# Layer-0 batch schedule: slot table re-timed and the backward segment-max scan moved into the preceding period

A Trainium2 kernel in raw Bass, reviewed for correctness before it was run.

## The reference

~~~python
import numpy as np
import jax
import jax.numpy as jnp
def _softmax(x, axis=-1):
    return jax.nn.softmax(x, axis=axis)
def _gelu(x):
    return jax.nn.gelu(x, approximate=True)
def _silu(x):
    return jax.nn.silu(x)
def _sigmoid(x):
    return jax.nn.sigmoid(x)
def _layernorm(x, axis=-1, eps=1e-05):
    m = jnp.mean(x, axis=axis, keepdims=True)
    v = jnp.var(x, axis=axis, keepdims=True)
    return (x - m) / jnp.sqrt(v + eps)
def _scatter_add(tgt, idx, src, axis=0):
    return tgt.at[idx].add(src)
def _segment_sum(src, seg, n):
    return jax.ops.segment_sum(src, seg, n)
kernel_name = 'mk_gnn_resnorm_d2_gnn_r32_a4d7d7'
def setup_inputs(seed: int=0):
    np.random.seed(seed)
    _w = jnp.asarray
    def _rec_inputs():
        import jax
        import jax.numpy as jnp
        _gk = jax.random.key(seed)
        x = -0.0003713 + 1 * jax.random.normal(jax.random.fold_in(_gk, 1), (3125, 256), jnp.float32)
        _s = jax.random.randint(jax.random.fold_in(_gk, 2), (25000,), 0, 3125, jnp.int32)
        _d = jax.random.randint(jax.random.fold_in(_gk, 3), (25000,), 0, 3125, jnp.int32)
        _loop = jnp.arange(3125, dtype=jnp.int32)
        src = jnp.concatenate([_s, _d, _loop])
        dst = jnp.concatenate([_d, _s, _loop])
        _o = jnp.argsort(dst, stable=True)
        src = src[_o]
        dst = dst[_o]
        edge_attr_3 = -1.09012e-05 + 0.99985 * jax.random.normal(jax.random.fold_in(_gk, 11), (53125, 3), jnp.float32)
        return (x, src, dst, edge_attr_3)
    x, src, dst, edge_attr_3 = _rec_inputs()
    def _L0_gnn_setup():
        import jax, jax.numpy as jnp
        import numpy as np
        N = 50000
        E = 25000
        F_DIM = 256
        H = 4
        C = 64
        SLOPE = 0.2
        def gat_layer(x, src, dst, W, a_src, a_dst, bias, heads, out_ch):
            n = x.shape[0]
            xW = (x @ W).reshape(n, heads, out_ch)
            alpha_s = jnp.sum(xW * a_src, axis=-1)
            alpha_d = jnp.sum(xW * a_dst, axis=-1)
            e = jax.nn.leaky_relu(alpha_s[src] + alpha_d[dst], SLOPE)
            m = jax.ops.segment_max(e, dst, num_segments=n)
            w = jnp.exp(e - m[dst])
            z = jax.ops.segment_sum(w, dst, num_segments=n)
            alpha = w / z[dst]
            out = jax.ops.segment_sum(xW[src] * alpha[:, :, None], dst, num_segments=n)
            return out.reshape(n, heads * out_ch) + bias
        key = jax.random.key(seed)
        ks = jax.random.split(key, 11)
        s = 0.05
        return {'x': jax.random.normal(ks[0], (N, F_DIM), jnp.float32), 'edge_index': jax.random.randint(ks[1], (2, E), 0, N), 'W1': jax.random.normal(ks[2], (F_DIM, H * C), jnp.float32) * s, 'a_src1': jax.random.normal(ks[3], (H, C), jnp.float32) * s, 'a_dst1': jax.random.normal(ks[4], (H, C), jnp.float32) * s, 'b1': jnp.zeros((H * C,), jnp.float32), 'W2': jax.random.normal(ks[5], (H * C, F_DIM), jnp.float32) * s, 'a_src2': jax.random.normal(ks[6], (1, F_DIM), jnp.float32) * s, 'a_dst2': jax.random.normal(ks[7], (1, F_DIM), jnp.float32) * s, 'b2': jnp.zeros((F_DIM,), jnp.float32)}
    _L0_gnn_all = _L0_gnn_setup()
    _L0_gnn_in = {k: v for k, v in _L0_gnn_all.items() if k in ('W1', 'a_src1', 'a_dst1', 'b1', 'W2', 'a_src2', 'a_dst2', 'b2')}
    del _L0_gnn_all
    def _L1_gnn_setup():
        import jax, jax.numpy as jnp
        import numpy as np
        N = 50000
        E = 12500
        IN = 256
        H = 8
        D = 32
        EF = 3
        key = jax.random.key(seed)
        ks = jax.random.split(key, 8)
        x = jax.random.normal(ks[0], (N, IN), dtype=jnp.float32)
        edge_index = jax.random.randint(ks[1], (2, E), 0, N, dtype=jnp.int64)
        edge_attr = jax.random.normal(ks[2], (E, EF), dtype=jnp.float32)
        W = jax.random.normal(ks[3], (H * D, IN), dtype=jnp.float32) * np.float32(np.sqrt(2.0 / (IN + H * D)))
        a_src = jax.random.normal(ks[4], (H, D), dtype=jnp.float32) * np.float32(np.sqrt(2.0 / (H + D)))
        a_dst = jax.random.normal(ks[5], (H, D), dtype=jnp.float32) * np.float32(np.sqrt(2.0 / (H + D)))
        edge_W = jax.random.normal(ks[6], (H * D, EF), dtype=jnp.float32) * np.float32(np.sqrt(2.0 / (EF + H * D)))
        edge_b = jnp.zeros((H * D,), dtype=jnp.float32)
        bias = jnp.zeros((H * D,), dtype=jnp.float32)
        return {'x': x, 'W': W, 'a_src': a_src, 'a_dst': a_dst, 'edge_W': edge_W, 'edge_b': edge_b, 'bias': bias, 'edge_attr': edge_attr, 'edge_index': edge_index}
    _L1_gnn_all = _L1_gnn_setup()
    _L1_gnn_in = {k: v for k, v in _L1_gnn_all.items() if k in ('W', 'a_src', 'a_dst', 'edge_W', 'edge_b', 'bias')}
    del _L1_gnn_all
    return {'x': x, 'src': src, 'dst': dst, 'edge_attr_3': edge_attr_3, 'L0_gnn_W1': _L0_gnn_in['W1'], 'L0_gnn_a_src1': _L0_gnn_in['a_src1'], 'L0_gnn_a_dst1': _L0_gnn_in['a_dst1'], 'L0_gnn_b1': _L0_gnn_in['b1'], 'L0_gnn_W2': _L0_gnn_in['W2'], 'L0_gnn_a_src2': _L0_gnn_in['a_src2'], 'L0_gnn_a_dst2': _L0_gnn_in['a_dst2'], 'L0_gnn_b2': _L0_gnn_in['b2'], 'L1_gnn_W': _L1_gnn_in['W'], 'L1_gnn_a_src': _L1_gnn_in['a_src'], 'L1_gnn_a_dst': _L1_gnn_in['a_dst'], 'L1_gnn_edge_W': _L1_gnn_in['edge_W'], 'L1_gnn_edge_b': _L1_gnn_in['edge_b'], 'L1_gnn_bias': _L1_gnn_in['bias']}
def reference(x, src, dst, edge_attr_3, L0_gnn_W1, L0_gnn_a_src1, L0_gnn_a_dst1, L0_gnn_b1, L0_gnn_W2, L0_gnn_a_src2, L0_gnn_a_dst2, L0_gnn_b2, L1_gnn_W, L1_gnn_a_src, L1_gnn_a_dst, L1_gnn_edge_W, L1_gnn_edge_b, L1_gnn_bias):
    import jax
    import jax.numpy as jnp
    def _L0_gnn_ref(x, edge_index, W1, a_src1, a_dst1, b1, W2, a_src2, a_dst2, b2):
        import jax, jax.numpy as jnp
        import numpy as np
        N = 50000
        E = 25000
        F_DIM = 256
        H = 4
        C = 64
        SLOPE = 0.2
        def gat_layer(x, src, dst, W, a_src, a_dst, bias, heads, out_ch):
            n = x.shape[0]
            xW = (x @ W).reshape(n, heads, out_ch)
            alpha_s = jnp.sum(xW * a_src, axis=-1)
            alpha_d = jnp.sum(xW * a_dst, axis=-1)
            e = jax.nn.leaky_relu(alpha_s[src] + alpha_d[dst], SLOPE)
            m = jax.ops.segment_max(e, dst, num_segments=n)
            w = jnp.exp(e - m[dst])
            z = jax.ops.segment_sum(w, dst, num_segments=n)
            alpha = w / z[dst]
            out = jax.ops.segment_sum(xW[src] * alpha[:, :, None], dst, num_segments=n)
            return out.reshape(n, heads * out_ch) + bias
        loop = jnp.arange(N)
        src = jnp.concatenate([edge_index[0], loop])
        dst = jnp.concatenate([edge_index[1], loop])
        h = jax.nn.elu(gat_layer(x, src, dst, W1, a_src1, a_dst1, b1, H, C))
        return gat_layer(h, src, dst, W2, a_src2, a_dst2, b2, 1, F_DIM)
    def _L1_gnn_ref(x, W, a_src, a_dst, edge_W, edge_b, bias, edge_attr, edge_index):
        import jax, jax.numpy as jnp
        import numpy as np
        N = 50000
        E = 12500
        IN = 256
        H = 8
        D = 32
        EF = 3
        n = x.shape[0]
        h = (x @ W.T).reshape(n, H, D)
        src, dst = (edge_index[0], edge_index[1])
        h_src = h[src]
        h_dst = h[dst]
        alpha = jnp.einsum('ehd,hd->eh', h_src, a_src) + jnp.einsum('ehd,hd->eh', h_dst, a_dst)
        enc = jax.nn.relu(edge_attr @ edge_W.T + edge_b).reshape(-1, H, D)
        alpha = alpha + jnp.sum(enc * h_dst, axis=-1)
        alpha = jnp.where(alpha >= 0, alpha, 0.2 * alpha)
        amax = jax.ops.segment_max(alpha, dst, num_segments=n)
        ex = jnp.exp(alpha - amax[dst])
        denom = jax.ops.segment_sum(ex, dst, num_segments=n)
        attn = ex / jnp.maximum(denom[dst], 1e-10)
        out = jax.ops.segment_sum(h_src * attn[..., None], dst, num_segments=n)
        return out.reshape(n, H * D) + bias
    edge_index = jnp.stack([src, dst])
    x = _layernorm(x + _L0_gnn_ref(x, edge_index, L0_gnn_W1, L0_gnn_a_src1, L0_gnn_a_dst1, L0_gnn_b1, L0_gnn_W2, L0_gnn_a_src2, L0_gnn_a_dst2, L0_gnn_b2), axis=-1)
    x = _layernorm(x + _L1_gnn_ref(x, L1_gnn_W, L1_gnn_a_src, L1_gnn_a_dst, L1_gnn_edge_W, L1_gnn_edge_b, L1_gnn_bias, edge_attr_3, edge_index), axis=-1)
    return x
_drawn_inputs = setup_inputs
def setup_inputs(seed=0):
    import zlib
    import numpy as np
    out = dict(_drawn_inputs(seed))
    spreads = {'L0_gnn_b1': (0.0, 0.1),
     'L0_gnn_b2': (0.0, 0.1),
     'L1_gnn_edge_b': (0.0, 0.1),
     'L1_gnn_bias': (0.0, 0.1)}
    factors = {'L0_gnn_a_src1': 2.816, 'L0_gnn_a_dst1': 8.0, 'L0_gnn_a_src2': 8.0, 'L0_gnn_a_dst2': 31.93}
    for name, (base, spread) in spreads.items():
        noise = np.random.default_rng([zlib.crc32(name.encode()), seed]).standard_normal(out[name].shape)
        drawn = base * np.exp(spread * noise) if base else spread * noise
        out[name] = jnp.asarray(drawn.astype(out[name].dtype))
    for name, factor in factors.items():
        out[name] = (out[name] * factor).astype(out[name].dtype)
    return out
~~~

## The kernel before

This version passed the check below.

Parts that the change does not touch are left out, as marked.

~~~python
from contextlib import ExitStack
import concourse.bass as bass
from concourse import mybir
F32 = mybir.dt.float32
I32 = mybir.dt.int32
BF16 = mybir.dt.bfloat16
ALU = mybir.AluOpType
ACT = mybir.ActivationFunctionType
AX = mybir.AxisListType
P = 128
N = 3125
D = 256
E = 53125
BLOCKS = -(-N // P)
FULL = N // P
REST = N - FULL * P
TILES = -(-E // P)
SLOTS = TILES + BLOCKS - 1
B = 11
K = SLOTS // B
BPAD = 12
Q = SLOTS // 4
BIG = 1.0e30
FAR = 200000.0
RING = 3
EPS = 1e-5
SLOPE = 0.2
SEED = 4
GATHERS = ((0, 4), (4, 8), (8, B))
FACES = ((0, 2), (2, 4), (4, 6), (6, 8), (8, 10), (10, B))
G = len(FACES)
assert SLOTS == B * K and SLOTS == 4 * Q and Q <= P
HEADS = (4, 1, 8)
CH = tuple(D // h for h in HEADS)
COLS = (CH[0] + 2, CH[1] + 2, CH[2] + 1)
VALS = tuple(h * c for h, c in zip(HEADS, COLS))
ROW = tuple(v + h for v, h in zip(VALS, HEADS))
VMAX, RMAX = max(VALS), max(ROW)
SELF = (True, True, False)
META = tuple(h + 3 for h in HEADS)
EARLY = (1, 1, 4)
HOTS = ((0, 6), (6, B))
OWNER = ("AVAAVAAVAAV", "VAAAAAAAAAA", "VAVAPAPAPAP")
OWN = tuple({e: tuple(s for s in range(B) if o[s] == e) for e in "VAP"} for o in OWNER)
LEAD = (3, 2, 2)
TROW = 8
XPART = 4
PAIRS = (BLOCKS + 1) // 2
READY = (range(0, 8), range(8, 14), range(14, 20), range(20, BLOCKS))
NR = len(READY)
BIASED = 11
LATE = B // 2
FIRST = 3
SOON = 17
CLEARED = ((0, 6), (6, B), (B, 18), (18, BLOCKS))
AHEAD = 11
PEN_F, PEN_B, PEN_L, PEN_R, START = range(5)
AT = (
    dict(tops2=1, links=3, finish=5, mask=6, scores=7, tops=10, hot=4, load=5,
         link=5, exp=7, weights=8, hotT=(3, 4), copy=8,
         endsT=2, cols=4, weightsT=7, hotP=(1, 2), adst=6, scoresT=9),
    dict(tops2=0, links=1, finish=5, mask=6, scores=7, tops=10, hot=3, load=8,
         link=2, exp=7, weights=7, hotT=(0, 1), copy=7,
         endsT=1, cols=4, weightsT=7, hotP=(0, 1), adst=5, scoresT=8),
    dict(links=2, finish=5, mask=10, scores=5, tops=10, hot=7, load=7,
         link=3, exp=6, weights=8, hotT=(2, 6), copy=9,
         endsT=1, cols=4, weightsT=7, hotP=(1, 5), adst=3, scoresT=8),
)
def faces(k):
    if k == 0:
        late = ((6, 0), (7, 1), (8, 2), (9, 3), (10, 4), (10, 5))
        return [(i, 2, i) for i in range(G)] + [(p, 3, i) for p, i in late]
    return [(p, k + 3, i) for i, p in enumerate((0, 2, 4, 6, 8, 9))] if k + 3 < K else []
class Batch:
    def __init__(self, j, u):
        self.j, self.u = (j + u // RING), u % RING
        self.k = self.j * RING + self.u
    def after(self, n):
        return Batch(self.j, self.u + n)
def gat_kernel(nc, x, src, dst, edge_attr, w1, as1, ad1, b1, w2, as2, ad2, b2, w3, as3, ad3, edge_w, edge_b, b3, out):
    ctx = ExitStack()
    with ctx:
        def sb(name, shape, dt=F32):
            return ctx.enter_context(nc.sbuf_tensor(name, shape, dt))
        def dram(name, shape, dt=F32):
            return nc.dram_tensor(name, shape, dt, kind="Internal").ap()
        def sem(name):
            return ctx.enter_context(nc.semaphore(name))
        dst_pad = dram("dst_pad", (TILES * P,), I32)
        src_pad = dram("src_pad", (TILES * P,), I32)
        attr_pad = dram("attr_pad", (TILES * P * 3,))
        flags_d = dram("flags_d", (SLOTS, 5 * P))
        chain_d = dram("chain_d", (2, SLOTS))
        carry_d = dram("carry_d", (SLOTS, 2, P))
        attrT_d = dram("attrT_d", (9, SLOTS * P), BF16)
        loc_d = dram("loc_d", (SLOTS * P,), BF16)
        table = [dram(f"table{l}", (BLOCKS * P, ROW[l])) for l in range(3)]
        nodes = sb("nodes", [P, BLOCKS, D])
        sums = sb("sums", [P, BLOCKS * VMAX])
        late = sb("late", [P, (BLOCKS * 3 * D + RING * B * P) // 2])
        rows = sb("rows", [P, RING, B, RMAX])
        onehot = sb("onehot", [P, RING, B, P])
        onehotT = sb("onehotT", [P, RING, B * P], BF16)
        locb = sb("locb", [P, RING, B * P], BF16)
        flags = sb("flags", [8 * B, RING, 5, P])
        chain = sb("chain", [1, RING, 8 * (2 * B + 1)])
        carry = sb("carry", [2, RING, P])
        index_all = sb("index_all", [P, SLOTS], I32)
        blk = sb("blk", [1, K * BPAD], I32)
        ntab = sb("ntab", [P, BLOCKS, 16])
        dtab = sb("dtab", [P, BLOCKS, 8])
        dtab3 = sb("dtab3", [P, BLOCKS, 3, 8], BF16)
        score = sb("score", [P, 2, 8 * B])
        adsum = sb("adsum", [P, 8 * B])
        scoreT = sb("scoreT", [8 * B, 2, P])
        top = sb("top", [8 * B, 3, P])
# ... lines 117 to 203 left out
        bank = [ctx.enter_context(nc.psum_tensor(f"bank{i}", [P, 512], F32)) for i in range(8)]
        ps_hot, ps_T, ps_e = bank[0], bank[1], bank[2]
        ps_hotb = [[bank[i][:, :].bitcast(BF16) for i in two] for two in ((0, 7), (0, 7), (0, 0))]
        AD, WT, QT, FAC = 0, 264, 352, 440
# ... lines 208 to 214 left out
        names = (
            "hot hotp hotT "
            "ad sc1 sc2 sc3 sc "
            "scT scp top0 topf top "
            "endp runl runr "
            "link col seg1 seg "
            "rdrop rrise rscale fac resc "
            "diff exp mask wp w fresh "
            "mulv mula mulp agg add "
            "facep encp enc prod dot "
# ... lines 225 to 301 left out
        MARKS = {}
        block = ctx.enter_context(nc.Block())
        @block.vector
        def _(dve):
            v = nc.vector
            seeded(dve, "hot sc1 sc2 sc3 sc top0 topf top runl runr fresh rdrop seg1 seg diff mask "
                        "resc mulv add prod dot tad biased h3 selfq selfz selfr e5 e6 e7 e8 sum stat aggr rst shf norm")
            regs = block_regs(dve, "blk_dve")
# ... lines 310 to 317 left out
            def ones_cols(l):
                H, V, C = HEADS[l], COLS[l], CH[l]
# ... lines 320 to 323 left out
            def products(l):
                H = HEADS[l]
# ... lines 326 to 513 left out
            for l in range(3):
                H, C, V, VV = HEADS[l], CH[l], COLS[l], VALS[l]
# ... lines 516 to 540 left out
                else:
# ... lines 542 to 554 left out
                    for b in range(split, B):
                        split3(b)
                def hot(t, l=l):
                    kk = l * K + t.k
                    need(dve, "hotp", 2 * (kk - 2))
# ... lines 560 to 562 left out
                    dve.wait_ge(s_early[l][t.u], (t.j + 1) * (16 * EARLY[l]))
                    done(v.tensor_scalar(onehotT[:, t.u, :], locb[:, t.u, :], pidx[:, :], None, ALU.is_equal), "hot")
                def scores(t, l=l, H=H, VV=VV):
                    kk = l * K + t.k
                    n = 2 * H if SELF[l] else H
# ... lines 568 to 589 left out
                def tops(t, l=l, H=H):
                    kk = l * K + t.k
                    R = H * B
# ... lines 593 to 604 left out
                def tops2(t, l=l, H=H):
                    kk = l * K + t.k
                    R = H * B
                    need(dve, "topf", kk + 1)
                    need(dve, "endp", kk)
                    done(v.tensor_tensor_scan(top[0:R, 2, ::-1], flags[0:R, t.u, PEN_B, ::-1], top[0:R, 1, ::-1],
                                              -BIG, ALU.add, ALU.max), "top")
                def links(t, l=l, H=H):
                    kk = l * K + t.k
                    R, R1 = H * B, H * (B + 1)
                    need(dve, "endp", kk + 1)
                    need(dve, "link", kk)
                    need(dve, "rdrop", kk)
                    done(v.tensor_tensor_scan(runs[0:1, 0, 0:R1], links_left(t, H), ps_left[:, 0:R1], -BIG,
# ... lines 619 to 627 left out
                def finish_tops(t, l=l, H=H):
                    kk = l * K + t.k
                    R = H * B
# ... lines 631 to 641 left out
                def mask(t, l=l, H=H):
                    kk = l * K + t.k
                    R = H * B
                    need(dve, "exp", kk + 1)
                    done(v.tensor_tensor(expT[0:R, 1, :], expT[0:R, 1, :], flags[0:R, t.u, START, :], ALU.mult),
                         "mask")
                def rescale(t, left, l=l, H=H, V=V, VV=VV):
                    kk = l * K + t.k
# ... lines 650 to 677 left out
                    w = (hi - lo) * D
                    need(dve, "enc", n + 1)
                    need(dve, "encp", n + 1)
                    done(v.tensor_tensor(prod[:, i % 2, 0:w], prod[:, i % 2, 0:w], ps_hdst[i % 2][:, 0:w], ALU.mult),
                         "prod")
                def dot2(t, i):
                    n = t.k * G + i
                    lo, hi = FACES[i]
                    need(dve, "prod", n + 1)
                    if i == 0:
                        need(dve, "scT", l * K + t.k - 2)
                    done(v.tensor_reduce(dots[:, t.u, :, lo:hi].rearrange("p h s -> p s h"),
                                         prod[:, i % 2, 0:(hi - lo) * D].rearrange("p (s h c) -> p s h c", h=8, c=CH[2]),
                                         AX.X, ALU.add), "dot")
                def bias_add(b, l=l):
                    if b == 0:
                        dve.wait_ge(s_bias, 16 * 3)
                        need(dve, "yTp", (1 if l == 0 else 3) * BLOCKS)
                    done(v.tensor_tensor(nodes[:, b, :], nodes[:, b, :], bias[:, 1 if l == 0 else 2, :], ALU.add), "biased")
                def load(t):
                    dve.load(regs[t.u], blk[0:1, bass.ds(t.k * BPAD, B)])
                def early_blocks(s, l=l):
                    if l < 2 and s in (0, 8):
                        need(dve, "selfr", l * NR + 1 + s // 8)
                    if l < 2 and s == 0:
                        table_written(dve, l)
                        ones_cols(l + 1)
                    if l == 0:
                        own_rows((s - 3,))
                    elif l == 1:
                        if s == 0:
                            need(dve, "biased", BLOCKS)
                        residual(s)
                        if s % 2:
                            statistics(twos[s // 2], 0)
                        if s % 2 and s > 2:
                            normal_rows(twos[s // 2 - 1])
                    else:
                        if s == 0:
                            need(dve, "biased", 2 * BLOCKS)
                        residual2(s)
                        if s % 2:
                            statistics(twos[s // 2], BLOCKS)
                        for j in {9: (0,), 10: (1, 2)}.get(s, ()):
                            closing(twos[j])
                def period(t, left, l=l):
                    n1, n2, n3, n4 = (t.after(i) for i in (1, 2, 3, 4))
                    rescale(t, left)
                    if l == 2 and t.k == 0:
                        hot(n3)
                    plan = faces(t.k) if l == 2 else []
                    for s in range(B):
                        if l == 2 and left > 2 and s == AT[l]["tops"]:
                            tops(n2)
                        if left > 1:
                            if l < 2 and s == AT[l]["tops2"]:
                                tops2(n1)
                            if s == AT[l]["links"]:
                                links(n1)
                            if s == AT[l]["finish"]:
                                finish_tops(n1)
                            if s == AT[l]["mask"] and SELF[l]:
                                mask(n1)
                        if s + LEAD[l] in OWN[l]["V"]:
                            mul(t, s + LEAD[l])
                        if left > 1 and s + LEAD[l] - B in OWN[l]["V"]:
                            mul(n1, s + LEAD[l] - B)
                        if s == AT[l]["hot"]:
                            if l < 2 and left > 3:
                                hot(n3)
                            elif l == 2 and left > 4:
                                hot(n4)
                        now = [(k, i) for p, k, i in plan if p + 1 == s]
                        for k, i in now:
                            dot(Batch(k // RING, k % RING), i)
                        if left > 1 and s == AT[l]["load"]:
                            load(n1)
                        if left > 2:
                            if s == AT[l]["scores"]:
                                scores(n2)
                            if l < 2 and s == AT[l]["tops"]:
                                tops(n2)
                        add(t, s)
                        if l == 2 and left > 2 and s == AT[l]["tops"]:
                            tops2(n2)
                        if l == 0 and s in (3, 9) and 0 <= 2 * (t.k - 3) + s // 9 < BLOCKS:
                            bias_add(2 * (t.k - 3) + s // 9)
                        if l == 2 and left in (2, 3) and BIASED + (3 - left) * B + s < BLOCKS:
                            bias_add(BIASED + (3 - left) * B + s)
                        for g in ready_after(t, s):
                            if l < 2:
                                self_weights(l, g)
                            else:
                                last_weights(g)
                        if left == 1:
                            early_blocks(s)
                        for k, i in now:
                            dot2(Batch(k // RING, k % RING), i)
                    for p, k, i in plan:
                        if p == B - 1:
                            dots_of(Batch(k // RING, k % RING), i)
                kk = l * K
                if l:
                    need(dve, "link", kk)
                    need(dve, "rdrop", kk)
                done(v.memset(runs[:, :, :], -BIG), "fresh")
                t0, t1, t2 = (Batch(0, k) for k in range(3))
                def dots_of(t, *groups):
                    for i in groups:
                        dot(t, i)
                        dot2(t, i)
                hot(t0)
                hot(t1)
                if l == 2:
                    for b in range(B, SOON):
                        split3(b)
                hot(t2)
                if l == 2:
                    scores_out()
                if l == 0:
                    edge_parts()
                    ch(v.memset(sums[:, :], 0.0))
                if l < 2:
                    for f in (scores, tops, tops2, links, finish_tops, mask):
                        f(t0)
                    if l == 0:
                        edge_weights()
                else:
                    for i in range(G):
                        dots_of(t0, i)
                        for b in splits_with(i):
                            split3(b)
                    for b in range(0, 5):
                        bias_add(b)
                    scores(t0)
                    for b in range(5, 7):
                        bias_add(b)
                    tops(t0)
                    tops2(t0)
                    dots_of(t1, 0)
                    for b in range(7, 9):
                        bias_add(b)
                    dots_of(t1, 1)
                    links(t0)
                    for b in range(9, BIASED):
                        bias_add(b)
                    dots_of(t1, 2)
                    finish_tops(t0)
                    dots_of(t1, 3)
                for s in range(LEAD[l]):
                    if s in OWN[l]["V"]:
                        mul(t0, s)
                if l == 2:
                    dots_of(t1, 4, 5)
                scores(t1)
                tops(t1)
                if l == 2:
                    tops2(t1)
                if l == 1:
                    dve.wait_ge(p_pool, 26)
                if l == 2:
                    need(dve, "zero", len(CLEARED))
                load(t0)
                batches(dve, period)
            last_weights(NR - 1)
            last = range(0)
            for two in twos + [range(0)]:
                for b in two:
                    if b >= AHEAD:
                        residual2(b)
                if two and two[-1] >= AHEAD:
                    statistics(two, BLOCKS)
                if last and last[0] >= 6:
                    closing(last)
                last = two
        @block.sync
        def _(sp):
            left = TILES * P - E
            last = TILES - left
            sp.wait_ge(p_pool, 1)
            for lo, hi in ((0, 112), (112, P - 1)):
                sp.dma_start(dst_all[lo:hi, :], dst[lo * TILES:hi * TILES].rearrange("(p t) -> p t", t=TILES)
                             ).then_inc(s_dst, 16)
            sp.dma_start(dst_all[P - 1:P, 0:last], dst[(P - 1) * TILES:E].rearrange("(a n) -> a n", a=1)
                         ).then_inc(s_dst, 16)
            for i, a in enumerate((as1, ad1)):
                sp.dma_start(avec[0][:, i, :], a.rearrange("h c -> (h c)").partition_broadcast(P)).then_inc(s_avec[0], 16)
            sp.dma_start(dst_pad[0:E], dst).then_inc(s_dpad, 16)
            sp.wait_ge(p_pool, 3)
            sp.dma_start(dst_pad[E:].rearrange("(a n) -> a n", a=1), tail_i[:, 0:left]).then_inc(s_dpad, 16)
            sp.dma_start(src_pad[0:E], src).then_inc(s_pad, 16)
            sp.dma_start(src_pad[E:].rearrange("(a n) -> a n", a=1), tail_i[:, P:P + left]).then_inc(s_pad, 16)
            sp.dma_start(wts[1][:, :, 0:D], w2.rearrange("(c p) n -> p c n", p=P)).then_inc(s_w, 16)
            sp.dma_start(w3in, w3.rearrange("(c p) n -> p c n", p=P)).then_inc(s_w, 16)
            sp.wait_ge(p_pool, 8)
            sp.dma_start(attr_pad[0:3 * E], edge_attr.rearrange("e j -> (e j)")).then_inc(s_apad, 16)
            sp.dma_start(attr_pad[3 * E:].rearrange("(a n) -> a n", a=1), tail_f[:, 0:3 * left]).then_inc(s_apad, 16)
            for l, pair in ((1, (as2, ad2)), (2, (as3, ad3))):
                for i, a in enumerate(pair):
                    sp.dma_start(avec[l][:, i, :], a.rearrange("h c -> (h c)").partition_broadcast(P)
                                 ).then_inc(s_avec[l], 16)
            def edge_tables():
                sp.dma_start(flags_d.rearrange("(c q) f -> q c f", c=4),
                             flg.rearrange("p c t e -> p c (t e)")).then_inc(s_flag, 16)
                for i, v in enumerate((car, car1)):
                    sp.dma_start(carry_d[:, i, :].rearrange("(c q) e -> q c e", c=4), v).then_inc(s_flag, 16)
            def first_meta(t):
                q = t.k * B
                for h in range(HEADS[0]):
                    sp.dma_start(flags[h * B:(h + 1) * B, t.u, :, :].rearrange("p t e -> p (t e)"),
                                 flg[q:q + B, 0, :, :].rearrange("p t e -> p (t e)")).then_inc(s_meta[0][t.u], 16)
                for i, v in enumerate((car, car1)):
# ... lines 890 to 899 left out
            for l in range(3):
                H = HEADS[l]
                def early(t, l=l):
                    if t.k >= RING:
                        need(sp, "hot", l * K + t.k - 2)
                        if l == 2:
                            need(sp, "encp", (t.k - 2) * G)
# ... lines 907 to 918 left out
                def meta(t, l=l, H=H):
                    if t.k >= RING:
                        need(sp, "fac", l * K + t.k - 2)
                        need(sp, "mask" if SELF[l] else "diff", l * K + t.k - 2)
                    for h in range(H):
                        sp.dma_start(flags[h * B:(h + 1) * B, t.u, :, :].rearrange("p t e -> p (t e)"),
# ... lines 925 to 979 left out
        def _(pool):
# ... lines 981 to 1045 left out
            for l in range(3):
# ... lines 1047 to 1071 left out
                def mul(t, s, l=l):
                    H, V = HEADS[l], COLS[l]
# ... lines 1074 to 1078 left out
                def self_mul(b, l=l):
                    H = HEADS[l]
# ... lines 1081 to 1123 left out
        def _(act):
# ... lines 1125 to 1135 left out
            fetch(1)
            seeded(act, "link hotT scp rrise rscale exp w mula enc yT tval ex h2 std norm2 selfx zero")
            def clip(b):
                need(act, "e6", b + 1)
# ... lines 1140 to 1146 left out
            def turned(l, b):
                base = l * BLOCKS
                need(act, "yp", base + b - 2)
                need(act, "yTp", base + b + 1)
                done(a.copy(yT[:, b % 3, :, :].rearrange("p c n -> p (c n)"), ps_yT[l][b % 2][:, 0:2 * P]), "yT")
            def store(l, b):
                H, C, V, base = HEADS[l], CH[l], COLS[l], l * BLOCKS
# ... lines 1154 to 1156 left out
                row, y = trow[:, b % TROW, :], ps_y[l][b % 2]
                a.copy(ntab[:, b, 0:2 * H], y[:, D:D + 2 * H])
                if l == 2:
                    need(act, "h1", b - TROW + 1)
                    a.copy(hnode3[:, b, 0, :], y[:, 0:D])
                a.copy(row[:, H * V:H * V + H], y[:, D:D + H])
                done(a.copy(row[:, 0:H * V].rearrange("p (h c) -> p h c", h=H)[:, :, 0:C],
                            y[:, 0:D].rearrange("p (h c) -> p h c", h=H)), "tval")
            def deviation(blocks, first):
# ... lines 1166 to 1168 left out
            def split2(b):
                need(act, "h1", b + 1)
                done(a.copy(hnode3[:, b, 1, :], diff_of(b)), "h2")
            def rows_on(l, of):
                if l == 1:
# ... lines 1174 to 1181 left out
            for l in range(3):
                H, C, V = HEADS[l], CH[l], COLS[l]
# ... lines 1184 to 1199 left out
                else:
                    rows_on(l, range(B - 5, BLOCKS + 4))
                def hotT(t, g, l=l):
                    kk = l * K + t.k
                    lo, hi = HOTS[g]
                    need(act, "hotp", 2 * kk + g + 1)
                    need(act, "agg", (kk - 2) * B)
                    done(a.copy(onehot[:, t.u, lo:hi, :].rearrange("p s e -> p (s e)"),
                                ps_hotb[l][g][:, 0:(hi - lo) * P]), "hotT")
                def scores(t, l=l, H=H):
                    kk = l * K + t.k
                    n = 2 if SELF[l] else 1
                    need(act, "scT", kk + 1)
                    done(a.copy(scoreT[0:H * B, 0:n, :].rearrange("p a e -> p (a e)"),
                                ps_T[0:H * B, 0:n * P]), "scp")
                def link(t, l=l, H=H):
                    kk = l * K + t.k
                    need(act, "runr", kk + 1)
                    need(act, "col", kk)
                    to = [linkrow[0:1, i, 0:H * B].rearrange("p (h s) -> p h s", h=H) for i in range(2)]
                    a.copy(to[0], runs[0:1, 0, 0:H * (B + 1)].rearrange("p (h s) -> p h s", h=H)[:, :, 0:B])
                    done(a.copy(to[1][:, :, 0:B - 1], runs[0:1, 1, 0:H * B].rearrange("p (h s) -> p h s", h=H)[:, :, 1:]),
                         "link")
                def rescale(t, l=l, H=H):
                    kk = l * K + t.k
# ... lines 1225 to 1230 left out
                def expw(t, l=l, H=H):
                    kk = l * K + t.k
                    n = 2 if SELF[l] else 1
                    need(act, "diff", kk + 1)
                    done(a.activation(expT[0:H * B, 0:n, :], expT[0:H * B, 0:n, :], ACT.Exp), "exp")
                def weights(t, l=l, H=H, V=V):
                    kk = l * K + t.k
                    need(act, "wp", kk + 1)
                    if SELF[l]:
                        a.copy(rows[:, t.u, :, 0:H * V].rearrange("p s (h c) -> p h s c", h=H)[:, :, :, V - 1],
                               ps_e[:, QT:QT + H * B].rearrange("p (h s) -> p h s", h=H))
                    done(a.copy(wgt[:, t.u, 0:H * B], ps_e[:, WT:WT + H * B]), "w")
                def mul(t, s, l=l, H=H, V=V):
                    need(act, "w", l * K + t.k + 1)
# ... lines 1245 to 1255 left out
                def period(t, left, l=l):
                    n1, n2 = t.after(1), t.after(2)
                    plan = faces(t.k) if l == 2 else []
                    for s in range(B):
                        if left > 1:
                            if s == AT[l]["link"]:
                                link(n1)
                                rescale(n1)
                            if s == AT[l]["exp"]:
                                expw(n1)
                            if s == AT[l]["weights"]:
                                weights(n1)
                        if left > 2 and s == AT[l]["copy"]:
                            scores(n2)
                        for p, k, i in plan:
                            if p == s:
# ... lines 1272 to 1274 left out
                        if left > 1 and s + LEAD[l] - B in OWN[l]["A"]:
                            mul(n1, s + LEAD[l] - B)
                        if left > 2 and s in AT[l]["hotT"]:
                            hotT(n2, AT[l]["hotT"].index(s))
                        if l == 1 and left == 2 and s > 6:
                            self_scale(2 * s - 14)
# ... lines 1281 to 1303 left out
                if l < 2:
                    for t in (t0, t1):
                        for g in range(2):
                            hotT(t, g)
                    for f in (scores, link, rescale, expw, weights):
                        f(t0)
                    if l == 0:
                        for i, b in enumerate((b1, b2, b3)):
                            nc.scalar.dma_start(bias[:, i, :], b.partition_broadcast(P)).then_inc(s_bias, 16)
                else:
                    for b in range(B, SOON):
                        split2(b)
                    for i in range(G):
# ... lines 1317 to 1319 left out
                        if i in (0, G - 1):
                            clear(0 if i == 0 else 1)
                    scores(t0)
                    clear(2)
                    hotT(t0, 0)
                    encodes(t1, 0)
                    clear(3)
                    hotT(t0, 1)
                    encodes(t1, 1)
                    link(t0)
                    rescale(t0)
                    hotT(t1, 0)
                    encodes(t1, 2)
                    expw(t0)
                    hotT(t1, 1)
                    encodes(t1, 3)
                    weights(t0)
                for s in range(LEAD[l]):
                    if s in OWN[l]["A"]:
                        mul(t0, s)
                if l == 2:
                    encodes(t1, 4, 5)
                scores(t1)
                batches(act, period)
                if l == 1:
# ... lines 1345 to 1354 left out
        def _(pe):
# ... lines 1356 to 1422 left out
            for l in range(3):
                H, C, V, VV = HEADS[l], CH[l], COLS[l], VALS[l]
                base = l * BLOCKS
                rows_through(l, range(-BLOCKS, BLOCKS) if l == 0 else range(B - 5, BLOCKS))
                if l == 0:
                    pe.wait_ge(p_dve, MARKS["WA_DONE"])
                def hot(t, g, l=l):
                    kk = l * K + t.k
                    if g == 0:
                        need(pe, "hot", kk + 1)
                    need(pe, "hotT", 2 * kk + g - (1 if l < 2 else 0))
                    lo, hi = HOTS[g]
                    for s in range(lo, hi):
                        r = m.transpose(ps_hotb[l][g][:, (s - lo) * P:(s - lo + 1) * P], onehotT[:, t.u, s * P:(s + 1) * P],
                                        identb[:, :])
                    done(r, "hotp")
                def adst(t, l=l, H=H):
                    kk = l * K + t.k
                    need(pe, "hot", kk + 1)
                    need(pe, "w", kk - 1)
                    need(pe, "resc", kk - 1)
# ... lines 1444 to 1449 left out
                    done(r, "ad")
                def scoresT(t, l=l, H=H):
                    kk = l * K + t.k
                    if not SELF[l]:
# ... lines 1454 to 1463 left out
                    done(r, "scT")
                def endsT(t, l=l, H=H):
                    kk = l * K + t.k
                    need(pe, "runr", kk)
# ... lines 1468 to 1475 left out
                    done(r, "endp")
                def cols(t, l=l, H=H):
                    kk = l * K + t.k
                    need_apart(pe, ("link", kk + 1))
                    for i in range(2):
                        r = m.matmul(ps_col[0:H * B, i:i + 1], linkrow[0:1, i, 0:H * B], ones[0:1, :], start=True, stop=True)
                    done(r, "col")
                def factor(t, l=l, H=H):
# ... lines 1484 to 1488 left out
                    m.matmul(ps_e[:, FAC:FAC + H], carry[:, t.u, :], scale[:, 0:H],
                             start=True, stop=True).then_inc(ev["fac"], 1)
                def weightsT(t, l=l, H=H):
                    kk = l * K + t.k
                    need_apart(pe, ("exp", kk + 1), ("w", kk))
                    if l == 2 and 0 < t.k < K - 1:
                        need(pe, "sc1", kk + 2)
                    m_ = m.transpose(ps_e[:, WT:WT + H * B], expT[0:H * B, 0, :], ident[0:H * B, 0:H * B])
                    if SELF[l]:
                        need_apart(pe, ("mask", kk + 1))
                        m_ = m.transpose(ps_e[:, QT:QT + H * B], expT[0:H * B, 1, :], ident[0:H * B, 0:H * B])
                    done(m_, "wp")
                def sum_slot(t, s, l=l, VV=VV):
                    i = (l * K + t.k) * B + s
                    if s == 0:
                        need(pe, "hotT", 2 * (l * K + t.k) + 2)
                    weighted(pe, l, t.k, s)
                    need(pe, "add", i + 1 - len(ps_sum[l]))
                    done(m.matmul(sum_bank(l, t, s)[:, 0:VV], onehot[:, t.u, s, :], rows[:, t.u, s, 0:VV],
                                  start=True, stop=True), "agg")
                def encode(t, i):
                    n = t.k * G + i
                    if i == 0:
                        pe.wait_ge(s_early[2][t.u], (t.j + 1) * 16 * EARLY[2])
                        need(pe, "hot", 2 * K + t.k + 1)
                    need(pe, "enc", n)
                    lo, hi = FACES[i]
# ... lines 1516 to 1527 left out
                    done(r, "encp")
                def load(t):
                    pe.load(regs[t.u], blk[0:1, bass.ds(t.k * BPAD, B)])
                def small(t, s, left, l=l):
                    n1, n2 = t.after(1), t.after(2)
                    if left > 1:
                        if s == AT[l]["endsT"]:
                            endsT(n1)
                        if s == AT[l]["cols"]:
                            cols(n1)
                            factor(n1)
                        if s == AT[l]["weightsT"]:
                            weightsT(n1)
                    if left > 2:
                        if s in AT[l]["hotP"]:
                            hot(n2, AT[l]["hotP"].index(s))
                        if s == AT[l]["adst"]:
                            adst(n2)
                        if s == AT[l]["scoresT"]:
                            scoresT(n2)
                def period(t, left, l=l):
                    n3, n4 = t.after(3), t.after(4)
                    if left > 3 and l < 2:
                        load(n3)
                    for s in range(B):
                        if l == 2:
# ... lines 1554 to 1560 left out
                        if t.k == 0 and s == 5:
                            load(n3)
                        for p, k, i in faces(t.k):
                            if p == s:
                                encode(Batch(k // RING, k % RING), i)
                        if left > 4 and s == B - 1:
                            load(n4)
                if l < 2:
                    need(pe, "tad", l + 1)
                t0, t1, t2 = (Batch(0, k) for k in range(3))
                if l < 2:
                    for t in (t0, t1):
                        for g in range(2):
                            hot(t, g)
                    for t in (t0, t1, t2):
                        load(t)
                    adst(t0)
                    for f in (scoresT, endsT, cols, factor):
                        f(t0)
                    adst(t1)
                    weightsT(t0)
                    scoresT(t1)
                else:
                    need(pe, "h3", B)
                    pe.wait_ge(s_parts, 16 * 21)
                    load(t0)
                    for i in range(G):
                        encode(t0, i)
                    need(pe, "tad", l + 1)
                    adst(t0)
                    scoresT(t0)
                    load(t1)
                    need(pe, "h3", BLOCKS)
                    hot(t0, 0)
                    encode(t1, 0)
                    hot(t0, 1)
                    encode(t1, 1)
                    endsT(t0)
                    hot(t1, 0)
                    encode(t1, 2)
                    cols(t0)
                    factor(t0)
                    hot(t1, 1)
                    encode(t1, 3)
                    weightsT(t0)
                    encode(t1, 4)
                    encode(t1, 5)
                    adst(t1)
                    scoresT(t1)
                    load(t2)
                batches(pe, period)
_INS = ("x", "src", "dst", "edge_attr_3", "L0_gnn_W1", "L0_gnn_a_src1", "L0_gnn_a_dst1", "L0_gnn_b1", "L0_gnn_W2",
        "L0_gnn_a_src2", "L0_gnn_a_dst2", "L0_gnn_b2", "L1_gnn_W", "L1_gnn_a_src", "L1_gnn_a_dst", "L1_gnn_edge_W",
        "L1_gnn_edge_b", "L1_gnn_bias")
def kernel(**inputs):
# ... lines 1616 to 1620 left out
    for name in _INS:
        a = np.ascontiguousarray(inputs[name])
        arrays[f"in_{name}"] = a
        args.append(nc.dram_tensor(f"in_{name}", a.shape, mybir.dt.from_np(a.dtype), kind="ExternalInput").ap())
    out = nc.dram_tensor("out", (N, D), F32, kind="ExternalOutput").ap()
# ... lines 1626 to 1629 left out
~~~

## The change

The change shortens the dependent chain of small per-batch steps in the first graph layer. The backward scan `tops2` for batch n2 is issued straight after its forward scan, as the third layer already does, so `endsT` can start in slot 0 of the next period. Links, columns, factor, exponent, mask and weights then move one to three slots earlier. The transposes of the one-hot matrices move later, to fill the slots this frees.

~~~diff
--- before.py
+++ after.py
@@ -55,11 +55,11 @@
 CLEARED = ((0, 6), (6, B), (B, 18), (18, BLOCKS))
 AHEAD = 11
 PEN_F, PEN_B, PEN_L, PEN_R, START = range(5)
 AT = (
-    dict(tops2=1, links=3, finish=5, mask=6, scores=7, tops=10, hot=4, load=5,
-         link=5, exp=7, weights=8, hotT=(3, 4), copy=8,
-         endsT=2, cols=4, weightsT=7, hotP=(1, 2), adst=6, scoresT=9),
+    dict(links=1, finish=4, mask=5, scores=7, tops=10, hot=3, load=5,
+         link=2, exp=5, weights=7, hotT=(4, 6), copy=9,
+         endsT=0, cols=2, weightsT=6, hotP=(3, 4), adst=6, scoresT=8),
     dict(tops2=0, links=1, finish=5, mask=6, scores=7, tops=10, hot=3, load=8,
          link=2, exp=7, weights=7, hotT=(0, 1), copy=7,
          endsT=1, cols=4, weightsT=7, hotP=(0, 1), adst=5, scoresT=8),
     dict(links=2, finish=5, mask=10, scores=5, tops=10, hot=7, load=7,
@@ -729,9 +729,9 @@
                     for s in range(B):
                         if l == 2 and left > 2 and s == AT[l]["tops"]:
                             tops(n2)
                         if left > 1:
-                            if l < 2 and s == AT[l]["tops2"]:
+                            if l == 1 and s == AT[l]["tops2"]:
                                 tops2(n1)
                             if s == AT[l]["links"]:
                                 links(n1)
                             if s == AT[l]["finish"]:
@@ -757,9 +757,9 @@
                                 scores(n2)
                             if l < 2 and s == AT[l]["tops"]:
                                 tops(n2)
                         add(t, s)
-                        if l == 2 and left > 2 and s == AT[l]["tops"]:
+                        if l != 1 and left > 2 and s == AT[l]["tops"]:
                             tops2(n2)
                         if l == 0 and s in (3, 9) and 0 <= 2 * (t.k - 3) + s // 9 < BLOCKS:
                             bias_add(2 * (t.k - 3) + s // 9)
                         if l == 2 and left in (2, 3) and BIASED + (3 - left) * B + s < BLOCKS:
@@ -830,9 +830,9 @@
                 if l == 2:
                     dots_of(t1, 4, 5)
                 scores(t1)
                 tops(t1)
-                if l == 2:
+                if l != 1:
                     tops2(t1)
                 if l == 1:
                     dve.wait_ge(p_pool, 26)
                 if l == 2:
~~~

## The check

The check is the build for the chip, then a run in the instruction-level simulator with its race detector on. The run must end, and the outputs must be finite and agree with the reference within bounds. The ways it can end:

A. it passes
B. a data race: two accesses to the same memory (SBUF, PSUM or DRAM) that nothing orders, a PSUM bank conflict among them
C. a semaphore race: a wait that different increments can meet, or an increment or clear that is not ordered with a wait and can change what the wait sees
D. deadlock or hang: instructions wait on each other for ever, whether the build finds the cycle, the simulator stops, or the run times out
E. NaN or inf turns up in an output or on the way
F. wrong values: finite, but they differ from the reference by more than the check allows
G. a read of memory that was never written or still holds another tile's data, or an access out of bounds
H. the build refuses the kernel: no space, an operand or instruction that the hardware rules do not allow, or a check of the builder such as low-precision accumulation
I. the chip stops the program with an error

## The review, before the run

Notation: in period t, n1 and n2 are the next two batches. K = 440/11 = 40.

**Moved scan.** `tops2` for layer 0 now runs on batches 0 and 1 in the prologue, then on n2 while `left > 2`. That gives 40 increments of `top`, as before. `need(dve, "endp", kk)` for n2 means `endsT(n1)` is done, and that now sits in slot 0 of the same period. `top[.., 2]` is therefore free before it is rewritten. `finish_tops(n1)` (slot 4) precedes `tops(n2)` (slot 10) on the same engine, and DVE waits there for its `seg1`, so its read of `top[.., 2]` is complete. The missing `tops2` key is not looked up, because `l == 1 and ...` short-circuits. Safe.

**Deadlock walk, layer 0, period t.**
- PE `endsT(n1)` in slot 0 feeds DVE `links(n1)` in slot 1, then ACT `link`/`rescale` in slot 2.
- PE `cols` in slot 2, issued ahead of `factor`, feeds DVE `finish_tops` in slot 4, then ACT `expw` and DVE `mask` in slot 5.
- PE `weightsT(n1)` and `adst(n2)` in slot 6 feed ACT `weights(n1)` and DVE `scores(n2)` in slot 7.
- PE `scoresT(n2)` in slot 8 feeds ACT `scores(n2)` in slot 9, then DVE `tops`/`tops2` in slot 10.

No step waits on a later slot, provided `rdrop` is issued in `links`, as the order of the seeded names suggests. If it sat in `finish_tops`, PE would block in `factor` at slot 2 while DVE needs `agg` of slot 3. This is a small doubt.

**One-hot transposes.** `hot(n2, g)` in slots 3 and 4 waits for `hotT` of n1. ACT copies in slots 4 and 6. `agg` at (kk-2)*B protects `onehot`. Safe.

**scoreT.** ACT overwrites it after `scT(n2)`, which follows `sc(n2)` on DVE, after `finish_tops(n1)`. Safe.

**ps_e, bank 2.** This deserves the least trust. AD (0), WT (264), QT (352) and FAC (440) share one 2 KiB bank. The Trainium skill's page "PSUM — Partial Sum Buffer" says a TensorE write and a ScalarE read of the same bank and quadrant collide even at disjoint columns. The code respects this: `adst` waits on `w` and `resc`, whose columns it never writes, and layer 2's `weightsT` waits on `sc1`.

In the old table `adst=6, weightsT=7`, so PE ran `adst(n2)`, then `weightsT(n1)`. ACT's `weights(n1)` could start only after `wp`, when `adst(n2)` was already finished.

The new table has `weightsT=6` and `adst=6`. `small` tests `weightsT` first, in its `left > 1` group, and `adst` afterwards. PE now issues `weightsT(n1)`, raises `wp`, and goes straight into the `adst(n2)` matmuls. ACT is released by the same `wp` to run `a.copy(wgt[...], ps_e[:, WT:WT + H * B])` and the QT copy.

The guard in `adst` is `need(pe, "w", kk - 1)`. In period 0, n2 is batch 2, so it asks for one completed `weights`, that of batch 0. The dangerous reader is batch 1, which would need `w` at 2. The other waits, `hot` and `resc`, concern DVE. No hidden line of `adst` can wait for `weights(n1)`: with the old order that would have deadlocked. The PE write and the ACT read are therefore unordered in periods 0 to 37.

Layers 1 and 2 keep `adst` in an earlier slot (5 and 3 against 7). Layer 2's prologue does put `adst(t1)` after `weightsT(t0)`. There `encode(t1, 5)` waits on an ACT encode issued after `weights(t0)`, which closes the gap.

**Other ps_e pairs.** `factor(n1)` follows ACT `rescale(n1)`, itself after `weights(t)` and after DVE `rescale(t)`. `weightsT` holds `("w", kk)`. Ordered.

**Numerics, shapes, dtypes.** No operand, formula or size changes. The columns are disjoint, so the ideal values are unaffected; the fault is one of access ordering.

A 0.13, B 0.76, C 0.01, D 0.06, E 0.01, F 0.01, G 0.01, H 0.005, I 0.005.

Forecast: B

## The result

The version failed with a data race.

~~~text
PsumBankConflict: PSUM bank conflict (core 0): Activation READ(bank2) and the earlier PE WRITE(bank2) both use PSUM bank 2, partitions 0-31, and nothing orders them: the earlier instruction is PE instruction #203 and engine Activation is only synchronized with PE instructions through #202. Two engines may not access one 2048-byte PSUM bank within the same 32-partition quadrant at the same time, reads included and whether or not their bytes overlap (here partitions 0-127 on PE and 0-127 on Activation): the bank is one single-ported RAM per partition and the hardware does not arbitrate. On trn2 the NEFF runs to completion and NRT reports TRAINIUM_NC_ERROR_TYPE_PSUM_COLLISION (NRT_EXEC_COMPLETED_WITH_ERR, code 1004), a colliding read can return corrupted data and a colliding Activation or DVE write is mostly dropped; measured for every pairing of a PE write, an Activation read or write and a DVE read or write in one block, clean across quadrants and across banks. Order the two with a semaphore wait, or put them on different banks. (neuron-cc's scheduler fences such pairs, in a pass concourse does not run; Tile serializes the accesses to each PSUM bank.)
Prior Instruction I-39597 :  PE Matmult out=[dt.float32@bank2_set:[[512, 128], [1, 24]]] in=[dt.bfloat16@dtab3_set:R[PE_tmp_39595][[600, 128], [1, 24]], dt.bfloat16@onehotT_set+2816:[[4224, 128], [1, 128]]] start_tensor_calc=True stop_tensor_calc=True tile_size=(128, 128) tile_position=(0, 0) 
Current Instruction I-30916 : ACT TensorCopy wait:S[ev_wp]>=6 out=[dt.float32@rows_set+3057:[[8976, 128], [66, 4], [272, 11]]] in=[dt.float32@bank2_set+352:[[512, 128], [1, 44]]] 
~~~

## The repair

A later version passed the same check. Against the failing version:

~~~diff
--- before.py
+++ after.py
@@ -52,19 +52,19 @@
 LATE = B // 2
 FIRST = 3
 SOON = 17
 CLEARED = ((0, 6), (6, B), (B, 18), (18, BLOCKS))
 AHEAD = 11
 PEN_F, PEN_B, PEN_L, PEN_R, START = range(5)
 AT = (
     dict(links=1, finish=4, mask=5, scores=7, tops=10, hot=3, load=5,
          link=2, exp=5, weights=7, hotT=(4, 6), copy=9,
-         endsT=0, cols=2, weightsT=6, hotP=(3, 4), adst=6, scoresT=8),
+         endsT=0, cols=2, weightsT=6, hotP=(3, 4), adst=5, scoresT=8),
     dict(tops2=0, links=1, finish=5, mask=6, scores=7, tops=10, hot=3, load=8,
          link=2, exp=7, weights=7, hotT=(0, 1), copy=7,
          endsT=1, cols=4, weightsT=7, hotP=(0, 1), adst=5, scoresT=8),
     dict(links=2, finish=5, mask=10, scores=5, tops=10, hot=7, load=7,
          link=3, exp=6, weights=8, hotT=(2, 6), copy=9,
          endsT=1, cols=4, weightsT=7, hotP=(1, 5), adst=3, scoresT=8),
 )
 def faces(k):
     if k == 0:
~~~

## Why

**The lines at fault.** The new layer-0 entry has `endsT=0, cols=2, weightsT=6, hotP=(3, 4), adst=6, scoresT=8`. Before the change it had `weightsT=7` and `adst=6`. In `small`, `weightsT(n1)` sits in the `left > 1` group and `adst(n2)` in the later `left > 2` group. With equal slot numbers PE therefore issues `weightsT(n1)` first and `adst(n2)` straight after. The change reversed two PE steps that write the same bank.

**Why the order matters.** Both steps write `ps_e`, which is bank 2: `AD, WT, QT, FAC = 0, 264, 352, 440`. ACT's `weights(n1)` waits with `need(act, "wp", kk + 1)` and then copies the QT columns and the WT columns out of that bank. The last transpose of `weightsT(n1)` raises `wp`. From then on ACT may read bank 2 while PE goes on to write AD in it.

`adst` does not hold PE back. Its `need(pe, "w", kk - 1)` is counted for n2, so it asks for the `weights` of the batch before n1. Nothing there waits for `weights(n1)`.

**The message.**
- The reader takes `bank2_set+352`, 44 columns. That is QT with H * B = 4 * 11, so layer 0.
- Its destination is `rows_set+3057`. One ring slot of `rows` is 11 * 272 = 2992, and 3057 - 2992 = 65 = V - 1, so ring slot 1.
- The writer reads `onehotT_set+2816`. One ring slot is 11 * 128 = 1408, so this is ring slot 2, edge slot 0: the first matmul of `adst`, one batch later.
- "engine Activation is only synchronized with PE instructions through #202", and the writer is #203. This fits a `wp` raised by #202 and `adst` starting on the next instruction.

`wait:S[ev_wp]>=6` fits kk = 1 if the event counts start from `SEED = 4`; kk = 5 without a seed would be ring slot 2, which contradicts the destination. So the pair is most likely batch 1's `weights` against batch 2's `adst`, in period 0. That is the first period in which the new order occurs, since the layer-0 prologue still issues `adst(t1)` before `weightsT(t0)`.

**The repair.** Its only change is `adst=6` to `adst=5` in the layer-0 entry. PE now runs `adst(n2)` in slot 5 and `weightsT(n1)` in slot 6. The Trainium skill's page "TensorE: Matmul & The Clock Gate" says matmuls complete in program order, so when `wp` arrives the `adst(n2)` writes are finished. The existing semaphore now covers them. This is a cure: the two accesses are ordered, not hidden from the checker. `adst` in slot 5 waits for nothing new, because `w` and `resc` at kk - 1 concern batch t, whose `weights` ran in the previous period (for batch 0, in the prologue) and whose `rescale` opens this one.

Every other line of the change stays in the version that passed. The moved `tops2`, the earlier links, columns, factor, exponent and mask, and the later one-hot transposes have no part in the fault.

**Not settled.** The exact batch number rests on the reading of `SEED`. The failing run stopped at its first conflict, so whether that version had others is unknown. Setting `weightsT=7` beside `adst=6` would also restore the old order; not run.

## On a chip

Yes, it can do harm: the Trainium skill's page "PSUM — Partial Sum Buffer" says that a TensorE write and a ScalarE read of one bank and quadrant, even at disjoint columns, raise `PSUM_COLLISION` (status 1004) when they overlap, and that the colliding read mostly returns wrong data. Here that could corrupt the weights copied into `wgt` and `rows`. Whether the two overlap in time on a real run of this kernel was not measured; the code only shows that nothing keeps them apart.

## The review in hindsight

The review was right. What decided it was treating the equal slot numbers as a question of dispatch order: "`small` tests `weightsT` first, in its `left > 1` group, and `adst` afterwards." It then counted the one guard that might have helped, `need(pe, "w", kk - 1)`, and found it one batch short in period 0. The tool's pair matches: a QT read for one batch against the first `adst` matmul of the next.

It also closed the gap left by the unprinted lines of `adst` with an argument from the old order: a wait on `weights(n1)` there would have deadlocked the version that passed.

At least one pair on the bank was left open. The list of "Other ps_e pairs" does not say what orders DVE's `scores(n2)`, which `need(pe, "sc1", kk + 2)` in layer 2's `weightsT` suggests reads bank 2, against later PE writes. It did not affect the forecast. The `rdrop` doubt came to nothing: the repaired version keeps `cols=2` and `finish=4` and runs to its end.

## What to carry to other kernels

When a schedule table is re-timed, check entries that land in the same slot: the order of the tests in the dispatcher then decides the issue order, and it may be the reverse of the old one. For every PSUM bank shared by several small results, list all writers and readers on each engine, because disjoint columns give no protection. The completion semaphore of a PE instruction says nothing about the writes that PE issues after that instruction, so a write moved behind the increment loses cover that it had by position alone.
